# A change to a kernel

A Trainium2 kernel in raw Bass. Each change is traced through the code before it is run; then its result is given, and at the end why.

## The inputs

The reference program's inputs, by name, type and shape:

~~~text
x: float32 [6250, 256]
src: int32 [100000]
dst: int32 [100000]
L0_gnn_W_self: float32 [256, 256]
L0_gnn_W_neigh: float32 [256, 256]
L0_gnn_b: float32 [256]
L0_ffn_gamma: float32 [256]
L0_ffn_beta: float32 [256]
L0_ffn_Wr: float32 [256, 8]
L0_ffn_br: float32 [8]
L0_ffn_W1: float32 [8, 256, 512]
L0_ffn_b1: float32 [8, 512]
L0_ffn_W2: float32 [8, 512, 256]
L0_ffn_b2: float32 [8, 256]
~~~

## The kernel

This version passes the check below. Parts that the changes do not touch are left out, as marked.

~~~python
import math
from contextlib import ExitStack
import concourse.bass as bass
from concourse import mybir
P = 128
F32 = mybir.dt.float32
I32 = mybir.dt.int32
U32 = mybir.dt.uint32
ALU = mybir.AluOpType
ACT = mybir.ActivationFunctionType
AX = mybir.AxisListType
EPS = 1e-5
GT = 4
GS = 4
# ... lines 15 to 17 left out
XF = 3
XP = 6
XR = 10
XW = 3
XY = 6
CONSTS = 18
# ... lines 24 to 29 stand in the diff
TILE_GAP = 1.75
BLOCK_STEPS = {"turn": (0, 0), "copy": (1, 0), "product": (2, 1), "x1": (3, 1), "root": (3, 1), "normal": (4, 2),
# ... lines 32 to 34 left out
TILE_STEPS = {"turn": (0, 0), "copy": (1, 0), "hidden": (2, 1), "bias": (3, 1), "gelu": (3, 1), "result": (4, 2),
              "weigh": (5, 2), "add": (9, 5)}
DENSE_STEPS = {"hidden": 0, "bias": 1, "gelu": 1, "result": 2, "sum": 3}
def plan(NB, NG, NE):
    done_at = []
# ... lines 40 to 43 left out
    late = NB - 3
    block_at = {step: [] for step in BLOCK_STEPS}
# ... lines 46 to 54 left out
        for step, at in BLOCK_STEPS.items():
            block_at[step].append(first + at[n >= late])
    placed = [n + 1 - sum(d <= n for d in DENSE_BLOCKS) for n in range(NB)]
    lists = []
# ... lines 59 to 61 left out
    runs, tight, list_of = [], [], []
    at = 0.0
# ... lines 64 to 67 left out
    at = 0.0
    for c, (n, upto) in enumerate(lists):
        ready = max(block_at["scatter"][n], block_at["list"][n]) + 2
        for j in range(len(tight), upto):
# ... lines 72 to 74 left out
            at = max(at + (gap if tight[-1] else TILE_GAP), ready)
            list_of.append(c)
            runs.append((at + TILE_STEPS["hidden"][tight[-1]], True, j))
    order = []
    dense_at = {step: [] for step in DENSE_STEPS}
    tile_at = {step: [] for step in TILE_STEPS}
    slot = 0
    for at, is_tile, i in sorted(runs):
        slot = max(slot + 1, math.ceil(at))
        order.append((is_tile, i))
        if is_tile:
            for step, off in TILE_STEPS.items():
                tile_at[step].append(slot - TILE_STEPS["hidden"][tight[i]] + off[tight[i]])
        else:
# ... lines 89 to 95 stand in the diff
    NT = src.shape[1]
    NG = NT // GT
    DK = D // P
    NE, _, H = w1.shape
    HK = H // P
    R = D + 2
    NJ_ALL = (2 * NP + NE * (P - 1)) // P
    CAP = NP + P
# ... lines 104 to 120 stand in the diff
                   for i in range(UNITS - 1))
# ... lines 122 to 127 stand in the diff
    unchecked = {"skip_runtime_bounds_check_because": "worked out on the chip from node numbers, within these bounds"}
    with ExitStack() as ctx:
        def sb(name, shape, dt=F32):
            return ctx.enter_context(nc.sbuf_tensor(name, shape, dt))
        def sem(name):
            return ctx.enter_context(nc.semaphore(name))
        bank = [ctx.enter_context(nc.psum_tensor(f"bank{i}", [P, 512], F32)) for i in range(8)]
        turned_b, hidden_b, result_b, sums_b, product_b, small_b = bank[2:8]
# ... lines 136 to 139 left out
        w1_of = [heap[:, behind + s * DK * H:behind + (s + 1) * DK * H].rearrange("p (k h) -> p k h", k=DK) for s in range(XW)]
# ... lines 141 to 143 left out
        agg = sb("agg", [P, NB + 1, D + 1])
        ring = sb("ring", [P, GS * GT, D + 1])
        onehot = sb("onehot", [P, GS, GT, P])
# ... lines 147 to 157 left out
        upper = sb("upper", [P, P])
# ... lines 159 to 165 stand in the diff
        signs = sb("signs", [P, 2])
        eps_1 = sb("eps_1", [P, 1])
        eps_2 = sb("eps_2", [P, 1])
        empty_row = sb("empty_row", [P, R])
        src_sb = sb("src_sb", [P, NT], I32)
# ... lines 171 to 177 stand in the diff
        in_first = sb("in_first", [P, NG])
        base_f = in_first[0:1, :]
        in_second = sb("in_second", [P, NG])
        n_missed = sb("n_missed", [P, 2])
        missed_i = sb("missed_i", [1, 1], I32)
# ... lines 183 to 188 left out
        xf = [sb(f"xf{s}", [P, D]) for s in range(XF)]
        ff = [sb(f"ff{s}", [P, D]) for s in range(XF)]
        rows = [sb(f"rows{s}", [P, 2, R]) for s in range(XP)]
# ... lines 192 to 212 left out
        fresh = sb("fresh", [1, NE])
        upto = sb("upto", [1, NE + 1])
        handed = sb("handed", [1, NE])
# ... lines 216 to 218 left out
        list_f = sb("list_f", [1, 2, NJ_ALL])
        list_i = sb("list_i", [1, NJ_ALL, 2], I32)
# ... lines 221 to 229 stand in the diff
        y_out = [inside[:, s * D:(s + 1) * D] for s in range(in_scratch)] + [sb(f"y_out{s}", [P, D]) for s in range(in_scratch, XY)]
        small_in, dst_in, src_in, w2_in, b_in = (sem(n) for n in ("small_in", "dst_in", "src_in", "w2_in", "b_in"))
        x_in = [sem(f"x_in{c}") for c in range(LC_N)]
        consts, agg_zero, ring_ones = (sem(n) for n in ("consts", "agg_zero", "ring_ones"))
        var_ready, root_ready, stats_ready, feat_ready = (sem(n) for n in ("var_ready", "root_ready", "stats_ready", "feat_ready"))
        table_out = sem("table_out")
        trash_out = sem("trash_out")
        base_ready, base_bc, miss_sum, miss_bc, miss_ready = (
# ... lines 238 to 240 left out
        hot_ready, summed, added = (sem(n) for n in ("hot_ready", "summed", "added"))
        m_idx, m_gathered, m_hot, m_sum, m_add, edges_done = (
            sem(n) for n in ("m_idx", "m_gathered", "m_hot", "m_sum", "m_add", "edges_done"))
        gate_pe, gate_act, gate_dve, gate_pool, gate_sp = (sem(f"gate_{n}") for n in ("pe", "act", "dve", "pool", "sp"))
        class Pass:
            def __init__(self, name, planned):
                self.planned = planned
                def one(n):
                    return sem(f"{name}_{n}")
                def ring_of(n, depth):
                    return [sem(f"{name}_{n}{s}") for s in range(depth if planned else 1)]
# ... lines 252 to 274 left out
                self.hidden = one("hidden")
                self.biased = one("biased")
# ... lines 277 to 283 stand in the diff
                self.c_choose = one("c_choose")
                self.c_place = one("c_place")
# ... lines 286 to 292 stand in the diff
            def nth(self, n):
                return rank[n] if self.planned else n
            def unit(self, j):
                return unit_of_tile[j] if self.planned else j
            def slot(self, n, depth):
                return n % depth if self.planned else 0
            def use(self, n, depth):
                return n // depth + 1 if self.planned else n + 1
            def freed(self, n, depth):
                return max(n - depth + 1, 0) if self.planned else n
# ... lines 303 to 308 stand in the diff
            return t[bass.ds(b * P, P), :]
        def blocks_in(t, step, ahead=0):
            return [n for n in range(NB) if block_at[step][n] - ahead == t]
        def routed_in(t, step):
            return [n for n in blocks_in(t, step) if n < LAST and n not in DENSE_BLOCKS]
        def tiles_in(t, step, ahead=0):
# ... lines 315 to 322 stand in the diff
        @block.sync
        def _(sp):
            def hold(s, v):
                if isinstance(v, int) and v == 0:
                    return
                sp.wait_ge(s, v)
                if not isinstance(v, int):
                    sp.sem_inc(gate_sp, 1)
# ... lines 331 to 347 left out
            sp.wait_ge(consts, CONSTS)
            sp.dma_start(out[NP:NP + P, :], empty_row[:, 0:D]).then_inc(trash_out, 16)
            sp.dma_start(rows_tab[NE * CAP:NE * CAP + P, :], empty_row[:, :]).then_inc(trash_out, 16)
# ... lines 351 to 364 stand in the diff
                        sp.wait_ge(S.scattered[m % XP], 32 * (m // XP + 1))
                else:
                    sp.wait_ge(S.scattered[0], 32 * (n + 1))
            def close_lists(S, n_lists):
                sp.wait_ge(S.listed, n_lists)
                for e0 in range(0, NE, 4):
                    ends = load_values(mybir.EngineType.SP, end_i[0:1, e0:e0 + 4], NE * CAP - P, **unchecked)
                    for end in ends:
                        sp.dma_start(rows_tab[bass.ds(end, P), :], empty_row[:, :]).then_inc(S.ends_out, 16)
# ... lines 374 to 381 stand in the diff
                w = unit_of_dense[u] % XW
                hold(main.hidden, main.freed(unit_of_dense[u], XW))
                for k in range(DK):
# ... lines 385 to 391 stand in the diff
                w = S.slot(S.unit(j), XW)
                hold(S.hidden, S.freed(S.unit(j), XW))
                e, = load_values(mybir.EngineType.SP, list_i[0:1, bass.ds(j, 1), 0], NE - 1, **unchecked)
                for k in range(DK):
                    sp.dma_start(w1_of[w][:, k, :], w1[bass.ds(e, 1), k * P:(k + 1) * P, :].rearrange("o p h -> p (o h)")).then_inc(S.w1_in[w], 16)
            load_nodes(main, 0, NB - 1)
            seen = -1
            for t in range(END):
                if t in range(1, 2 * HK, 2):
                    k = t // 2
                    sp.wait_ge(summed, t)
                    sp.dma_start(w2_sb[:, k, :, :], w2[:, k * P:(k + 1) * P, :].rearrange("e p d -> p e d")).then_inc(w2_in, 16)
                if t == 2 * HK + 1:
# ... lines 405 to 412 stand in the diff
                for u in early_in(t, "hidden", 2):
                    load_early_w1(u)
                for u in early_in(t, "sum", -1):
# ... lines 416 to 447 stand in the diff
                load_w1_of(again, 0)
# ... lines 449 to 454 stand in the diff
                if isinstance(v, int) and v == 0:
                    return
                pool.wait_ge(s, v)
                if not isinstance(v, int):
                    pool.sem_inc(gate_pool, 1)
            precise = {"allow_small_or_imprecise_dtypes": True}
# ... lines 461 to 467 stand in the diff
            pool.memset(signs[:, 0:1], 0.5).then_inc(consts, 1)
            pool.memset(signs[:, 1:2], -0.5).then_inc(consts, 1)
# ... lines 470 to 476 stand in the diff
            pool.wait_ge(consts, 1)
            pool.affine_select(out=ident[:, :], in_=ones[:, :], compare_op=ALU.is_equal, fill=0.0,
                               base=0, pattern=[[-1, P]], channel_multiplier=1).then_inc(consts, 1)
            pool.affine_select(out=upper[:, :], in_=ones[:, :], compare_op=ALU.is_gt, fill=0.0,
                               base=0, pattern=[[1, P]], channel_multiplier=-1).then_inc(consts, 1)
# ... lines 482 to 485 left out
            def gather(t):
# ... lines 487 to 489 left out
                for i in range(GT):
                    k = g * GT + i
                    pool.indirect_dma_start(ring[:, q * GT + i, 0:D], None, x if t < RAW else table,
                                            bass.IndirectOffsetOnAxis(src_sb[:, k:k + 1], 0)).then_inc(gathered[q], 16)
            def scatter_rows(S, n):
                s = S.slot(S.nth(n), XP)
                hold(S.second, S.nth(n) + 1)
                hold(S.rows_set, S.nth(n) + 1)
# ... lines 498 to 514 stand in the diff
            pool.wait_ge(ring_ones, 1)
            for c in range(LC_N - 2):
                if c < RAW:
                    gather(c)
# ... lines 519 to 539 stand in the diff
                    pool.wait_ge(m_idx, t + 1)
                    pool.sem_inc(gate_pool, 1)
                    pool.indirect_dma_start(ring[:, 0, 0:D], None, table,
                                            bass.IndirectOffsetOnAxis(idx[:, 0:1], 0)).then_inc(m_gathered, 16)
# ... lines 544 to 554 stand in the diff
                if isinstance(v, int) and v == 0:
                    return
                act.wait_ge(s, v)
                if not isinstance(v, int):
                    act.sem_inc(gate_act, 1)
# ... lines 560 to 626 left out
            def copy_row(S, j):
# ... lines 628 to 631 left out
                for k in range(DK):
                    last = act.activation(row_t[s][:, k, :], turned_b[:, k * P:(k + 1) * P], ACT.Identity,
                                          bias=gb_sb[:, 1, k:k + 1], scale=gb_sb[:, 0, k:k + 1])
                last.then_inc(S.row_copied, 1)
# ... lines 636 to 639 left out
# ... lines 640 to 645 stand in the diff
# ... lines 646 to 657 left out
                for n in blocks_in(t, "root"):
# ... lines 659 to 664 stand in the diff
# ... lines 665 to 680 left out
        def _(pe):
            def hold(s, v):
                if isinstance(v, int) and v == 0:
                    return
                pe.wait_ge(s, v)
                if not isinstance(v, int):
                    pe.sem_inc(gate_pe, 1)
# ... lines 688 to 756 left out
            def count(S, c, n):
                pe.wait_ge(S.acc_set, S.nth(n) + 1)
                if c:
                    pe.wait_ge(S.listed, c)
                issued["count"] += 1
                pe.matmul(small_b[0:1, D + 32:D + 32 + NE], ones[:, 0:1], placed_so_far[:, :], start=True, stop=True).then_inc(S.counted, 1)
# ... lines 763 to 828 left out
            for t in range(END):
# ... lines 830 to 837 left out
                for j in tiles_in(t, "hidden"):
# ... lines 839 to 862 left out
                if t == 3:
                    pe.wait_ge(miss_sum, 1)
                    pe.matmul(small_b[0:1, 0:1], n_missed[:, 0:1], ones[:, 0:1], start=True, stop=True).then_inc(miss_bc, 1)
# ... lines 866 to 877 stand in the diff
# ... lines 878 to 896 left out
        def _(dve):
            def hold(s, v):
                if isinstance(v, int) and v == 0:
                    return
                dve.wait_ge(s, v)
                if not isinstance(v, int):
                    dve.sem_inc(gate_dve, 1)
            links = [0]
            def link(ins):
                links[0] += 1
                ins.then_inc(chain, 1)
                dve.wait_ge(chain, links[0])
# ... lines 909 to 956 left out
            def one_hots(t):
                g, q = NG - 1 - t, t % GS
                if t >= GS:
                    dve.wait_ge(summed, t - GS + 1)
# ... lines 961 to 964 left out
# ... lines 965 to 980 stand in the diff
# ... lines 981 to 989 left out
# ... lines 990 to 998 stand in the diff
                    f, g = NB - 1 - n, NG - 1 - done_at[n]
                    last = dve.tensor_copy(claim[:, f - 1:f], block_i[:, g:g + 1])
# ... lines 1001 to 1028 left out
            def x1_sums(S, n):
                s, s2 = S.slot(n, XF), S.slot(n, 2)
                after = linker(S.c_sum, 2 * n, 2)
# ... lines 1032 to 1051 stand in the diff
                hold(S.scattered[p], 32 * (S.use(S.nth(n), XP) - 1))
                if S.planned and n - 1 in DENSE_BLOCKS:
                    hold(S.normal_turned, n)
                dve.tensor_scalar(rows[p][:, 0, 0:D], x1, nmv[s2][:, 0:1], nscale[s2][:, 0:1],
                                  ALU.subtract, ALU.mult).then_inc(S.normal, 1)
# ... lines 1057 to 1070 left out
            def slots(S, n, b):
# ... lines 1072 to 1075 left out
                after(dve.tensor_tensor(chosen_place[:, :, :], choice[s2][:, :, :],
                                        places[:, :].unsqueeze(1).broadcast_to([P, 2, NE]), ALU.mult))
# ... lines 1078 to 1084 stand in the diff
            def hand_out(S, c, first, upto_n, whole):
                k = upto_n - first
# ... lines 1087 to 1092 stand in the diff
                else:
# ... lines 1094 to 1109 left out
                after(dve.tensor_reduce(list_f[:, 1, 0:k], reach[:, 0:k, :], AX.X, ALU.add))
# ... lines 1111 to 1116 stand in the diff
                hold(S.result, S.freed(u, 2))
# ... lines 1118 to 1120 left out
                                  ALU.add).then_inc(S.biased, 1)
# ... lines 1122 to 1128 stand in the diff
                dve.tensor_scalar(y[:, :], y[:, :], row[S.slot(j, XR)][:, D:D + 1], None, ALU.mult).then_inc(S.y_set, 1)
            dense_hidden_b, dense_result_b = (hidden_b, bank[0]), (result_b, bank[1])
            def dense_shares(n, first):
# ... lines 1132 to 1137 left out
                after(dve.tensor_scalar(spread[0][:, :], choice[s][:, 0, :], two_shares[:, 0:1], None, ALU.mult))
# ... lines 1139 to 1145 stand in the diff
                                         op0=ALU.mult, op1=ALU.add).then_inc(d_sum, 1)
                dve.wait_ge(d_sum, 2 * u + 1)
                dve.wait_ge(main.result, unit_of_dense[u] + 1)
                dve.scalar_tensor_tensor(out=y, in0=result_b[:, 0:D], scalar=spread[1][:, e:e + 1], in1=y,
                                         op0=ALU.mult, op1=ALU.add).then_inc(d_sum, 1)
            def dense_bias(e):
                if e == 0:
                    dve.wait_ge(main.result, UNITS)
                if e >= 2:
                    dve.wait_ge(d_result, e - 1)
                dve.wait_ge(d_hidden, e + 1)
# ... lines 1157 to 1163 stand in the diff
                dve.wait_ge(d_sum, 2 * (EARLY + e) + 1)
                dve.wait_ge(d_result, e + 1)
                dve.scalar_tensor_tensor(out=y, in0=dense_result_b[e % 2][:, 0:D], scalar=spread[1][:, e:e + 1], in1=y,
                                         op0=ALU.mult, op1=ALU.add).then_inc(d_sum, 1)
            of_tile, window_of = {}, {}
            for t in range(END):
# ... lines 1170 to 1181 left out
                if t == 3:
# ... lines 1183 to 1189 stand in the diff
                    if u == 0:
                        dve.wait_ge(b_in, 32)
                    hidden_bias(main, unit_of_dense[u], u % NE)
                for j in tiles_in(t, "bias"):
                    dve.wait_ge(main.listed, list_of[j] + 1)
                    of_tile[j] = expert(j)
                    hidden_bias(main, main.unit(j), of_tile[j])
                for n in blocks_in(t, "list"):
# ... lines 1198 to 1203 stand in the diff
                    choose(main, n)
                for e in dense_in(t):
                    dense_bias(e)
                    if e == 0:
# ... lines 1208 to 1213 stand in the diff
                    if u % NE == 0:
# ... lines 1215 to 1218 left out
                if 1 <= t <= NG:
                    hold(main.sums_turned, len([n for n in range(LAST) if block_at["turn"][n] <= t]))
# ... lines 1221 to 1241 stand in the diff
                def finish_again(n):
# ... lines 1243 to 1255 left out
                dve.wait_ge(again.listed, 1)
# ... lines 1257 to 1262 stand in the diff
    import concourse.bacc as bacc
# ... lines 1264 to 1269 left out
        whole = np.full(e_pad, fill, a.dtype)
# ... lines 1271 to 1291 left out
~~~

## The check

Each version is built for the chip and then run in the instruction-level simulator with its race detector on. The run must end, and the outputs must be finite and agree with the reference within bounds. A version can fail by a data race, a semaphore race, a deadlock, NaN or inf, wrong values, a read of memory that it has not written, or a refusal by the build. The simulator fills memory that was never written with NaN and refuses most reads of bytes that still belong to an earlier tile.

## Change 1, to the kernel above

~~~diff
--- before.py
+++ after.py
@@ -24,6 +24,8 @@
 RAW = 4
 DENSE_BLOCKS = (0, 3, 6, 9)
 DENSE_GAP = (1.25, 2.4)
+MERGE_CLAIMS = ((32, 12), (40, 16), (46, 24))
+MERGE_BUFFERS = 5
 FIRST_LIST = 8
 LIST_STEP = 4
 FINISH_GAP = 3.45
@@ -89,7 +91,16 @@
             for step, off in DENSE_STEPS.items():
                 dense_at[step].append(slot + off)
     tile_at["add"] = [max(tile_at["add"][:j + 1]) for j in range(len(tight))]
-    return done_at, block_at, dense_at, lists, tile_at, list_of, order
+    merges = []
+    at = 0
+    for n, upto in (*MERGE_CLAIMS, (NB - 2, NB - 2)):
+        c = [n for n, _ in lists].index(n)
+        at = max(at, tile_at["add"][lists[c][1] - 1] + 4)
+        for m in range(len(merges) and merges[-1][0] + 1, upto + 1):
+            if m not in DENSE_BLOCKS:
+                merges.append((m, c, at if c < len(lists) - 1 and at < NG else None))
+                at += 2
+    return done_at, block_at, dense_at, lists, tile_at, list_of, order, merges
 def build(nc, x, src, dst, w_self, w_neigh, b_gnn, gamma, beta, w_r, b_r, w1, b1, w2, b2, out):
     NP, D = x.shape
     NB = NP // P
@@ -104,17 +115,19 @@
     first_of = [sum(CHUNKS[:c]) for c in range(len(CHUNKS) + 1)]
     LC_N = len(CHUNKS)
     assert first_of[-1] == NB and NG % GS == 0 and NJ_ALL <= P and DK == 2 and NE == 8
-    done_at, block_at, dense_at, lists, tile_at, list_of, order = plan(NB, NG, NE)
+    done_at, block_at, dense_at, lists, tile_at, list_of, order, merges = plan(NB, NG, NE)
     NJ = len(list_of)
     EARLY = NE * len(DENSE_BLOCKS)
     UNITS = EARLY + NJ
+    merge_buffer = [i % 2 if at is not None else i % MERGE_BUFFERS for i, (n, c, at) in enumerate(merges)]
+    merge_use = [merge_buffer[:i].count(merge_buffer[i]) for i in range(len(merges))]
+    STAGE_MERGES = len([at for n, c, at in merges if at is not None])
     unit_of_tile = [order.index((True, j)) for j in range(NJ)]
     unit_of_dense = [order.index((False, u)) for u in range(EARLY)]
     rank = [n - sum(d < n for d in DENSE_BLOCKS) for n in range(NB)]
     for d, n in enumerate(DENSE_BLOCKS):
         assert dense_at["sum"][NE * d] < block_at["choose"][n + 2]
         assert d < 1 or dense_at["hidden"][NE * d - 1] <= block_at["copy_normal"][n]
-        assert d < 2 or dense_at["sum"][NE * (d - 1) - 1] < block_at["x1"][n]
     for step, of_tile in (("hidden", "hidden"), ("bias", "bias"), ("gelu", "gelu"), ("result", "result"), ("sum", "weigh")):
         slots_of = [tile_at[of_tile][i] if is_tile else dense_at[step][i] for is_tile, i in order]
         assert all(slots_of[i] < slots_of[i + 1] or order[i][0] and order[i + 1][0] and slots_of[i] == slots_of[i + 1]
@@ -122,6 +135,7 @@
     DENSE = max(block_at["router"][NB - 1], tile_at["hidden"][-1] + 1)
     END = max(tile_at["add"][-1] + 1, DENSE + NE + 1)
     table = nc.dram_tensor("feature_table", [NP, D], F32, kind="Internal").ap()
+    node_rows = nc.dram_tensor("node_rows", [2 * NP + P, D], F32, kind="Internal").ap()
     rows_tab = nc.dram_tensor("expert_rows", [NE * CAP + P, R], F32, kind="Internal").ap()
     def load_values(engine, row, most, **check):
         return nc.values_load_multi_w_load_instructions(row, engines=[engine], min_val=0, max_val=most, **check)[1]
@@ -159,7 +173,7 @@
         ones = sb("ones", [P, P])
         iota = sb("iota", [P, P])
         iota_p = sb("iota_p", [P, 1])
-        node_i = sb("node_i", [P, NB], I32)
+        node_i = sb("node_i", [P, NB, 2], I32)
         caps = sb("caps", [P, NE + 1])
         rows_128 = sb("rows_128", [1, P])
         half = sb("half", [P, 2])
@@ -171,7 +185,6 @@
         dst_i = sb("dst_i", [P, NT], I32)
         inside = sb("inside", [P, NT])
         target = sb("target", [P, NT])
-        missed = sb("missed", [P, NT])
         idx = sb("idx", [P, 1], I32)
         base_i = sb("base_i", [P, NG], I32)
         block_i = sb("block_i", [1, NG], I32)
@@ -221,9 +234,14 @@
         end_i = sb("end_i", [1, NE], I32)
         spread = [sb(f"spread{c}", [P, NE]) for c in range(2)]
         two_shares = sb("two_shares", [P, 2])
-        acc = [dst_i[:, a * D:(a + 1) * D].bitcast(F32) for a in range(2)]
-        dense_t = dst_i[:, 2 * D:2 * D + DK * P].bitcast(F32).rearrange("p (k t) -> p k t", k=DK)
+        dense_t = dst_i[:, 0:DK * P].bitcast(F32).rearrange("p (k t) -> p k t", k=DK)
         assert 2 * D + DK * P <= NT
+        pair = sb("pair", [P, 2 * D])
+        ring_flat = ring[:, :, :].rearrange("p a b -> p (a b)")
+        merge_b = [dst_i[:, DK * P:DK * P + 2 * D].bitcast(F32), pair[:, :]]
+        merge_b += [ring_flat[:, k * 2 * D:(k + 1) * 2 * D] for k in range(MERGE_BUFFERS - 2)]
+        snap = sb("snap", [1, len(MERGE_CLAIMS), NE])
+        late = sb("late", [1, len(MERGE_CLAIMS) + 1])
         row = [sb(f"row{s}", [P, R]) for s in range(XR)]
         row_t = [sb(f"row_t{s}", [P, DK, P]) for s in range(2)]
         in_scratch = NT // D
@@ -277,7 +295,7 @@
                 self.gelu = one("gelu")
                 self.result = one("result")
                 self.y_set = one("y_set")
-                self.y_added = one("y_added")
+                self.y_put = ring_of("y_put", 2)
                 self.c_degree = one("c_degree")
                 self.c_sum = one("c_sum")
                 self.c_scale = one("c_scale")
@@ -286,7 +304,6 @@
                 self.c_list = one("c_list")
                 self.c_y = one("c_y")
                 self.node_in = ring_of("node_in", XF)
-                self.x1_out = ring_of("x1_out", XF)
                 self.scattered = ring_of("scattered", XP)
                 self.row_in = ring_of("row_in", XR)
                 self.w1_in = ring_of("w1_in", XW)
@@ -303,6 +320,9 @@
         main, again = Pass("p", True), Pass("r", False)
         d_hidden, d_biased, d_gelu, d_result, d_sum, d_share, d_out = (
             sem(n) for n in ("d_hidden", "d_biased", "d_gelu", "d_result", "d_sum", "d_share", "d_out"))
+        halved, merged = sem("halved"), sem("merged")
+        merge_sems = [(s, 16) for s in x_in] + [(sem(f"merge_out{k}"), 0) for k in range(2 * MERGE_BUFFERS - len(x_in))]
+        merge_in, merge_out = merge_sems[:MERGE_BUFFERS], merge_sems[MERGE_BUFFERS:]
         LAST = NB - 1
         block = ctx.enter_context(nc.Block())
         def nodes(t, b):
@@ -315,8 +335,18 @@
             return [j for j in range(NJ) if tile_at[step][j] - ahead == t]
         def early_in(t, step, ahead=0):
             return [u for u in range(EARLY) if dense_at[step][u] - ahead == t]
-        def stores_of(slot, n):
-            return len([m for m in range(n + 1) if m % XF == slot and m not in DENSE_BLOCKS])
+        def merges_in(t, ahead=0):
+            return [i for i in range(STAGE_MERGES) if merges[i][2] - ahead == t]
+        def merges_beside(e):
+            return range(STAGE_MERGES + 3 * e, min(STAGE_MERGES + 3 * (e + 1), len(merges)))
+        def tiles_put(hold, S, count):
+            if S.planned:
+                for k in range(2):
+                    hold(S.y_put[k], 16 * ((count + 1 - k) // 2))
+            else:
+                hold(S.y_put[0], 16 * count)
+        def x1_of(S, n):
+            return agg[:, NB - 1 - n, 0:D] if S.planned else agg[:, bass.ds(n, 1), 0:D].rearrange("p o d -> p (o d)")
         def dense_in(t):
             return [e for e in range(NE) if DENSE + e == t]
         list_at = {n: c for c, (n, upto_n) in enumerate(lists)}
@@ -351,14 +381,25 @@
             sp.wait_ge(table_out, 16 * LC_N)
             def load_nodes(S, n, b):
                 s = S.slot(n, XF)
-                hold(S.normal, S.freed(n, XF))
-                hold(S.x1_out[s], 16 * (stores_of(s, n - 1) if S.planned else n))
+                hold(S.x1_set, S.freed(n, XF))
                 sp.dma_start(xf[s][:, :], nodes(x, b)).then_inc(S.node_in[s], 16)
                 sp.dma_start(ff[s][:, :], nodes(table, b)).then_inc(S.node_in[s], 16)
-            def store_x1(S, n, b):
-                s = S.slot(n, XF)
-                hold(S.x1_set, n + 1)
-                sp.dma_start(nodes(out, b), xf[s][:, :]).then_inc(S.x1_out[s], 16)
+            def load_pair(i):
+                n, c, at = merges[i]
+                k = merge_buffer[i]
+                if k >= 2:
+                    sp.wait_ge(summed, NG)
+                out_sem, base = merge_out[k]
+                sp.wait_ge(out_sem, base + 16 * merge_use[i])
+                tiles_put(hold, main, lists[c][1])
+                b = NB - 1 - n
+                in_sem, _ = merge_in[k]
+                sp.dma_start(merge_b[k], node_rows[2 * P * b:2 * P * (b + 1), :].rearrange("(p c) d -> p (c d)", c=2)).then_inc(in_sem, 16)
+            def store_merged(i):
+                k = merge_buffer[i]
+                sp.wait_ge(merged, i + 1)
+                out_sem, _ = merge_out[k]
+                sp.dma_start(nodes(out, NB - 1 - merges[i][0]), merge_b[k][:, 0:D]).then_inc(out_sem, 16)
             def all_placed(S, n):
                 if S.planned:
                     for m in range(max(rank[n] - XP + 1, 0), rank[n] + 1):
@@ -374,8 +415,7 @@
                 sp.wait_ge(S.ends_out, 16 * NE)
             def load_w1(e):
                 w = (UNITS + e) % XW
-                hold(main.hidden, min(UNITS + e - XW + 1, UNITS))
-                hold(d_hidden, max(e - XW + 1, 0))
+                hold(main.hidden, UNITS + e - XW + 1)
                 for k in range(DK):
                     sp.dma_start(w1_of[w][:, k, :], w1[e, k * P:(k + 1) * P, :]).then_inc(main.w1_in[w], 16)
             def load_early_w1(u):
@@ -385,7 +425,7 @@
                     sp.dma_start(w1_of[w][:, k, :], w1[u % NE, k * P:(k + 1) * P, :]).then_inc(main.w1_in[w], 16)
             def load_rows(S, j):
                 s = S.slot(j, XR)
-                hold(S.y_added, 16 * S.freed(j, XR))
+                tiles_put(hold, S, S.freed(j, XR))
                 at, = load_values(mybir.EngineType.SP, list_i[0:1, bass.ds(j, 1), 1], NE * CAP, **unchecked)
                 sp.dma_start(row[s][:, :], rows_tab[bass.ds(at, P), :]).then_inc(S.row_in[s], 16)
             def load_w1_of(S, j):
@@ -405,8 +445,10 @@
                     sp.wait_ge(summed, t)
                     sp.dma_start(b1_sb[:, :, :], b1).then_inc(b_in, 16)
                     sp.dma_start(b2_sb[:, :, :], b2.broadcast_to([P, NE * D]).rearrange("p (e d) -> p e d", e=NE)).then_inc(b_in, 16)
-                for n in routed_in(t, "store"):
-                    store_x1(main, n, NB - 1 - n)
+                for i in merges_in(t, -1):
+                    store_merged(i)
+                for i in merges_in(t, 2):
+                    load_pair(i)
                 for n in blocks_in(t, "turn", 2):
                     if n:
                         load_nodes(main, n, NB - 1 - n)
@@ -416,32 +458,40 @@
                     if u % NE == NE - 1:
                         d = u // NE
                         sp.wait_ge(d_sum, 2 * (u + 1))
-                        sp.dma_start(nodes(out, NB - 1 - DENSE_BLOCKS[d]), acc[d % 2]).then_inc(d_out, 16)
+                        sp.dma_start(nodes(out, NB - 1 - DENSE_BLOCKS[d]), x1_of(main, DENSE_BLOCKS[d])).then_inc(d_out, 16)
                 for j in tiles_in(t, "hidden", 2):
                     load_w1_of(main, j)
                 for j in tiles_in(t, "turn", 2):
                     c = list_of[j]
                     if c > seen:
+                        sp.wait_ge(trash_out, 32)
                         all_placed(main, lists[c][0])
                         if c == len(lists) - 1:
                             close_lists(main, c + 1)
                         sp.wait_ge(main.listed, c + 1)
                         seen = c
                     load_rows(main, j)
-            for e in range(NE):
+            for e in range(XW):
                 load_w1(e)
+            for i in range(STAGE_MERGES, len(merges) + 3):
+                if i < len(merges):
+                    load_pair(i)
+                if i >= STAGE_MERGES + 3:
+                    store_merged(i - 3)
             sp.wait_ge(d_sum, 2 * (EARLY + NE))
-            sp.dma_start(nodes(out, 0), xf[LAST % XF][:, :]).then_inc(d_out, 16)
+            sp.dma_start(nodes(out, 0), agg[:, 0, 0:D]).then_inc(d_out, 16)
+            for k, (out_sem, base) in enumerate(merge_out):
+                sp.wait_ge(out_sem, base + 16 * merge_buffer.count(k))
             sp.wait_ge(trash_out, 32)
             sp.wait_ge(d_out, 16 * (len(DENSE_BLOCKS) + 1))
+            sp.wait_ge(miss_ready, 1)
             n_miss = sp.value_load(missed_i[0:1, 0:1], min_val=0, max_val=2 * NT * P)
             with sp.If(n_miss > 0):
+                sp.dma_start(dst_i[:, :], dst).then_inc(dst_in, 16)
                 sp.wait_ge(edges_done, 1)
                 load_nodes(again, 0, 0)
-                store_x1(again, 0, 0)
                 with sp.Fori(1, NB) as n:
                     load_nodes(again, n, n)
-                    store_x1(again, n, n)
                 all_placed(again, NB - 1)
                 close_lists(again, 1)
                 load_rows(again, 0)
@@ -449,6 +499,17 @@
                 with sp.Fori(1, NJ_ALL) as j:
                     load_rows(again, j)
                     load_w1_of(again, j)
+                def merge_again(n):
+                    in_sem, _ = merge_in[0]
+                    out_sem, base = merge_out[0]
+                    sp.dma_start(merge_b[0], node_rows[bass.ds(n * (2 * P), 2 * P), :].rearrange("(p c) d -> p (c d)", c=2)).then_inc(in_sem, 16)
+                    hold(merged, n + (len(merges) + 1))
+                    sp.dma_start(nodes(out, n), merge_b[0][:, 0:D]).then_inc(out_sem, 16)
+                    hold(out_sem, n * 16 + (base + 16 * (merge_buffer.count(0) + 1)))
+                sp.wait_ge(again.y_put[0], 16 * NJ_ALL)
+                merge_again(0)
+                with sp.Fori(1, NB) as n:
+                    merge_again(n)
         @block.gpsimd
         def _(pool):
             def hold(s, v):
@@ -461,7 +522,7 @@
             pool.memset(ones[:, :], 1.0).then_inc(consts, 1)
             pool.iota(iota[:, :], [[1, P]], base=0, channel_multiplier=0, **precise).then_inc(consts, 1)
             pool.iota(iota_p[:, :], [[0, 1]], base=0, channel_multiplier=1, **precise).then_inc(consts, 1)
-            pool.iota(node_i[:, :], [[P, NB]], base=0, channel_multiplier=1).then_inc(consts, 1)
+            pool.iota(node_i[:, :, :], [[2 * P, NB], [1, 2]], base=0, channel_multiplier=2).then_inc(consts, 1)
             pool.iota(caps[:, :], [[CAP, NE + 1]], base=0, channel_multiplier=0, **precise).then_inc(consts, 1)
             pool.iota(rows_128[:, :], [[P, P]], base=0, channel_multiplier=0, **precise).then_inc(consts, 1)
             pool.memset(half[:, :], 0.5).then_inc(consts, 1)
@@ -470,7 +531,7 @@
             pool.memset(eps_1[:, :], EPS).then_inc(consts, 1)
             pool.memset(eps_2[:, :], EPS * EPS).then_inc(consts, 1)
             pool.memset(empty_row[:, 0:D + 1], 0.0).then_inc(consts, 1)
-            pool.iota(empty_row[:, D + 1:R].bitcast(I32), [[0, 1]], base=NP, channel_multiplier=1).then_inc(consts, 1)
+            pool.iota(empty_row[:, D + 1:R].bitcast(I32), [[0, 1]], base=2 * NP, channel_multiplier=1).then_inc(consts, 1)
             pool.memset(placed_so_far[:, :], 0.0).then_inc(consts, 1)
             pool.memset(handed[:, :], 0.0).then_inc(consts, 1)
             pool.memset(upto[:, :], 0.0).then_inc(consts, 1)
@@ -498,17 +559,19 @@
                 for c in range(2):
                     pool.indirect_dma_start(rows_tab, bass.IndirectOffsetOnAxis(slot_i[s][:, c:c + 1], 0),
                                             rows[s][:, c, :], None).then_inc(S.scattered[s], 16)
-            def x1_stored(S, n):
+            def put_rows(S, j):
                 if S.planned:
-                    for s in range(XF):
-                        pool.wait_ge(S.x1_out[s], 16 * stores_of(s, n))
+                    hold(S.y_put[j % 2], 16 * (j // 2))
                 else:
-                    pool.wait_ge(S.x1_out[0], 16 * (n + 1))
-            def add_rows(S, j):
-                hold(S.y_added, 16 * j)
+                    hold(S.y_put[0], 16 * j)
                 hold(S.y_set, j + 1)
-                pool.indirect_dma_start(out, bass.IndirectOffsetOnAxis(row[S.slot(j, XR)][:, D + 1:R].bitcast(I32), 0),
-                                        y_out[S.slot(j, XY)][:, :], None, compute_op=ALU.add).then_inc(S.y_added, 16)
+                pool.indirect_dma_start(node_rows, bass.IndirectOffsetOnAxis(row[S.slot(j, XR)][:, D + 1:R].bitcast(I32), 0),
+                                        y_out[S.slot(j, XY)][:, :], None).then_inc(S.y_put[S.slot(j, 2)], 16)
+            def add_pair(i):
+                k = merge_buffer[i]
+                in_sem, base = merge_in[k]
+                pool.wait_ge(in_sem, base + 16 * (merge_use[i] + 1))
+                pool.tensor_tensor(merge_b[k][:, 0:D], merge_b[k][:, 0:D], merge_b[k][:, D:2 * D], ALU.add).then_inc(halved, 1)
             cleared = NB + 1 - (LC_N - 2) * LC
             clear(0, cleared)
             pool.wait_ge(src_in, 16)
@@ -519,21 +582,20 @@
                 pool.wait_ge(stats_ready, c + 2)
                 clear(cleared + c * LC, cleared + (c + 1) * LC)
             pool.wait_ge(table_out, 16 * LC_N)
-            seen = -1
             for t in range(END):
                 if RAW <= t < NG:
                     gather(t)
                 for n in routed_in(t, "scatter"):
                     scatter_rows(main, n)
                 for j in tiles_in(t, "add"):
-                    if list_of[j] > seen:
-                        seen = list_of[j]
-                        x1_stored(main, lists[seen][0])
-                        pool.wait_ge(trash_out, 32)
-                    add_rows(main, j)
-            pool.wait_ge(main.y_added, 16 * NJ)
+                    put_rows(main, j)
+            for i in range(STAGE_MERGES, len(merges)):
+                add_pair(i)
+            pool.wait_ge(miss_ready, 1)
             n_miss = pool.value_load(missed_i[0:1, 0:1], min_val=0, max_val=2 * NT * P)
             with pool.If(n_miss > 0):
+                pool.wait_ge(dst_in, 32)
+                pool.memset(ring[:, 0, D:D + 1], 1.0).then_inc(ring_ones, 1)
                 with pool.Fori(0, NT) as t:
                     pool.wait_ge(m_sum, NB * t + 1)
                     pool.tensor_copy(idx[:, 0:1], src_sb[:, bass.ds(t, 1)]).then_inc(m_idx, 1)
@@ -544,11 +606,10 @@
                 scatter_rows(again, 0)
                 with pool.Fori(1, NB) as n:
                     scatter_rows(again, n)
-                x1_stored(again, NB - 1)
-                add_rows(again, 0)
+                put_rows(again, 0)
                 with pool.Fori(1, NJ_ALL) as j:
-                    add_rows(again, j)
-                pool.wait_ge(again.y_added, 16 * NJ_ALL)
+                    put_rows(again, j)
+                pool.wait_ge(again.y_put[0], 16 * NJ_ALL)
         @block.scalar
         def _(act):
             def hold(s, v):
@@ -640,6 +701,11 @@
             def dense_gelu(e):
                 act.wait_ge(d_biased, e + 1)
                 act.activation(hid[e % 2], hid[e % 2], ACT.Gelu).then_inc(d_gelu, 1)
+                if e + XW < NE:
+                    w = (UNITS + e) % XW
+                    act.wait_ge(d_hidden, e + 1)
+                    for k in range(DK):
+                        act.dma_start(w1_of[w][:, k, :], w1[e + XW, k * P:(k + 1) * P, :]).then_inc(main.w1_in[w], 16)
             for t in range(END):
                 for n in blocks_in(t, "copy"):
                     copy_sums(main, n)
@@ -659,6 +725,7 @@
                     root(main, n)
                 for n in routed_in(t, "second"):
                     second_row(main, n)
+            act.wait_ge(miss_ready, 1)
             n_miss = act.value_load(missed_i[0:1, 0:1], min_val=0, max_val=2 * NT * P)
             with act.If(n_miss > 0):
                 act.wait_ge(edges_done, 1)
@@ -866,12 +933,13 @@
             pe.wait_ge(miss_ready, 1)
             n_miss = pe.value_load(missed_i[0:1, 0:1], min_val=0, max_val=2 * NT * P)
             with pe.If(n_miss > 0):
+                pe.wait_ge(ring_ones, 2)
                 with pe.Fori(0, NT) as t:
                     pe.wait_ge(m_gathered, 16 * (t + 1))
                     pe.sem_inc(gate_pe, 1)
                     with pe.Fori(0, NB) as w:
                         pe.wait_ge(m_hot, NB * t + w + 1)
-                        pe.wait_ge(m_add, NB * t + w + 1)
+                        pe.wait_ge(m_add, NB * t + w + 2)
                         pe.matmul(bank[0][:, 0:D + 1], onehot[:, 0, 0, :], ring[:, 0, :],
                                   start=True, stop=True).then_inc(m_sum, 1)
                 pe.wait_ge(edges_done, 1)
@@ -965,16 +1033,15 @@
             dve.wait_ge(consts, CONSTS)
             link(dve.tensor_copy(base_i[:, :], product_b[:, 0:NG]))
             by_group = inside[:, :].rearrange("p (g t) -> p g t", t=GT)
-            low = missed[:, :].bitcast(I32)
-            dve.tensor_scalar(low, dst_i[:, :], P - 1, None, ALU.bitwise_and)
             link(dve.tensor_tensor(by_group, dst_i[:, :].rearrange("p (g t) -> p g t", t=GT),
                                    base_i[:, :].unsqueeze(2).broadcast_to([P, NG, GT]), ALU.subtract))
+            dve.tensor_scalar(dst_i[:, :], dst_i[:, :], P - 1, None, ALU.bitwise_and)
             link(dve.tensor_scalar(target[:, :], inside[:, :], float(P), None, ALU.is_lt))
             link(dve.scalar_tensor_tensor(out=inside[:, :], in0=inside[:, :], scalar=0.0, in1=target[:, :],
                                           op0=ALU.is_ge, op1=ALU.mult))
             raw_scales(0)
             raw_scales(1)
-            link(dve.scalar_tensor_tensor(out=target[:, :], in0=low, scalar=1.0, in1=inside[:, :],
+            link(dve.scalar_tensor_tensor(out=target[:, :], in0=dst_i[:, :], scalar=1.0, in1=inside[:, :],
                                           op0=ALU.add, op1=ALU.mult))
             link(dve.tensor_scalar(target[:, :], target[:, :], -1.0, None, ALU.add))
             one_hots(0)
@@ -990,9 +1057,6 @@
             def claims():
                 link(dve.tensor_scalar(inside[:, :], inside[:, :], -1.0, 1.0, ALU.mult, ALU.add))
                 link(dve.tensor_reduce(n_missed[:, 0:1], inside[:, :], AX.X, ALU.add))
-                link(dve.scalar_tensor_tensor(out=missed[:, :], in0=dst_i[:, :], scalar=1.0, in1=inside[:, :],
-                                              op0=ALU.add, op1=ALU.mult))
-                link(dve.tensor_scalar(missed[:, :], missed[:, :], -1.0, None, ALU.add))
                 link(dve.tensor_reduce(fine[:, 0:1], down, AX.X, ALU.add))
                 link(dve.tensor_tensor(n_missed[0:1, 0:1], n_missed[0:1, 0:1], fine[:, 0:1], ALU.add))
                 for n in range(NB - 1):
@@ -1032,20 +1096,14 @@
                 hold(S.produced, n + 1)
                 after(dve.scalar_tensor_tensor(out=xf[s][:, :], in0=product_b[:, D:2 * D], scalar=ninv[s2][:, 0:1], in1=xf[s][:, :],
                                                op0=ALU.mult, op1=ALU.add))
-                x1 = xf[s][:, :]
-                if S.planned and n in DENSE_BLOCKS:
-                    d = DENSE_BLOCKS.index(n)
-                    x1 = acc[d % 2]
-                    hold(d_out, 16 * max(d - 1, 0))
+                x1 = x1_of(S, n)
                 dve.tensor_tensor(x1, xf[s][:, :], product_b[:, 0:D], ALU.add).then_inc(S.x1_set, 1)
                 hold(S.x1_set, n + 1)
                 after(dve.bn_stats(nstats[s2][:, :], x1))
                 dve.bn_aggr(nmv[s2][:, :], nstats[s2][:, :]).then_inc(S.moments, 1)
             def normal(S, n):
                 s2, p = S.slot(n, 2), S.slot(S.nth(n), XP)
-                x1 = xf[S.slot(n, XF)][:, :]
-                if S.planned and n in DENSE_BLOCKS:
-                    x1 = acc[DENSE_BLOCKS.index(n) % 2]
+                x1 = x1_of(S, n)
                 after = linker(S.c_scale, n, 1)
                 hold(S.root, n + 1)
                 after(dve.reciprocal(nscale[s2][:, :], nscale[s2][:, :]))
@@ -1078,7 +1136,7 @@
                 dve.tensor_tensor(placed_so_far[:, :], placed_so_far[:, :], both[s2][:, :], ALU.add).then_inc(S.acc_set, 1)
                 after(dve.tensor_reduce(slot_f[:, :], chosen_place[:, :, :], AX.X, ALU.add))
                 dve.tensor_copy(slot_i[s][:, :], slot_f[:, :])
-                dve.tensor_copy(rows[s][:, :, D + 1].bitcast(I32), node_i[:, bass.ds(b, 1)].broadcast_to([P, 2]))
+                dve.tensor_copy(rows[s][:, :, D + 1].bitcast(I32), node_i[:, bass.ds(b, 1), :].rearrange("p o c -> p (o c)"))
                 hold(S.shared, n + 1)
                 dve.scalar_tensor_tensor(out=rows[s][:, :, D], in0=signs[:, :], scalar=share[s2][:, 0:1], in1=half[:, :],
                                          op0=ALU.mult, op1=ALU.add).then_inc(S.rows_set, 1)
@@ -1087,6 +1145,8 @@
                 after = linker(S.c_list, 12 * c, 12)
                 dve.wait_ge(S.counted, c + 1)
                 counts = small_b[0:1, D + 32:D + 32 + NE]
+                if S.planned and lists[c][0] in [m for n, m in MERGE_CLAIMS]:
+                    dve.tensor_copy(snap[:, [m for n, m in MERGE_CLAIMS].index(lists[c][0]), :], counts)
                 if whole:
                     dve.tensor_tensor(end_i[:, :], counts, caps[0:1, 0:NE], ALU.add)
                     after(dve.tensor_scalar(full_i[:, :], counts, float(P - 1), None, ALU.add))
@@ -1111,6 +1171,22 @@
                 after(dve.scalar_tensor_tensor(out=list_f[:, 1, 0:k], in0=rows_128[:, 0:k], scalar=tile_0[:, 0:1], in1=list_f[:, 1, 0:k],
                                                op0=ALU.add, op1=ALU.add))
                 dve.tensor_scalar(list_i[:, first:upto_n, 1], list_f[:, 1, 0:k], float(NE * CAP), None, ALU.min).then_inc(S.listed, 1)
+            def merge_claim(k):
+                link(dve.scalar_tensor_tensor(out=fresh[:, :], in0=handed[:, :], scalar=float(P), in1=snap[:, k, :],
+                                              op0=ALU.mult, op1=ALU.is_lt))
+                link(dve.tensor_reduce(late[:, k:k + 1], fresh[:, :], AX.X, ALU.add))
+                if k == len(MERGE_CLAIMS) - 1:
+                    link(dve.tensor_reduce(late[:, k + 1:k + 2], late[:, 0:k + 1], AX.X, ALU.add))
+                    dve.tensor_tensor(missed_i[:, :], late[:, k + 1:k + 2], n_missed[0:1, 1:2], ALU.add).then_inc(miss_ready, 1)
+            def add_pair(i):
+                k = merge_buffer[i]
+                in_sem, base = merge_in[k]
+                dve.wait_ge(in_sem, base + 16 * (merge_use[i] + 1))
+                dve.tensor_tensor(merge_b[k][:, 0:D], merge_b[k][:, 0:D], merge_b[k][:, D:2 * D], ALU.add).then_inc(halved, 1)
+            def add_x1(i):
+                m = merge_b[merge_buffer[i]][:, 0:D]
+                dve.wait_ge(halved, i + 1)
+                dve.tensor_tensor(m, m, x1_of(main, merges[i][0]), ALU.add).then_inc(merged, 1)
             def expert(j):
                 return load_values(mybir.EngineType.DVE, list_i[0:1, bass.ds(j, 1), 0], NE - 1, **unchecked)[0]
             def hidden_bias(S, u, e):
@@ -1122,7 +1198,7 @@
             def weighted(S, j, e):
                 y = y_out[S.slot(j, XY)]
                 after = linker(S.c_y, j, 1)
-                hold(S.y_added, 16 * S.freed(j, XY))
+                tiles_put(hold, S, S.freed(j, XY))
                 hold(S.result, S.unit(j) + 1)
                 after(dve.tensor_tensor(y[:, :], result_b[:, 0:D], b2_sb[:, bass.ds(e, 1), :].rearrange("p o d -> p (o d)"),
                                         ALU.add))
@@ -1139,7 +1215,7 @@
                 after(dve.scalar_tensor_tensor(out=spread[1][:, :], in0=choice[s][:, 1, :], scalar=two_shares[:, 1:2],
                                                in1=spread[0][:, :], op0=ALU.mult, op1=ALU.add))
             def early_sum(u):
-                y, e = acc[u // NE % 2], u % NE
+                y, e = x1_of(main, DENSE_BLOCKS[u // NE]), u % NE
                 if u:
                     dve.wait_ge(d_sum, 2 * u)
                 dve.scalar_tensor_tensor(out=y, in0=b2_sb[:, e, :], scalar=spread[1][:, e:e + 1], in1=y,
@@ -1157,7 +1233,7 @@
                 dve.tensor_tensor(hid[e % 2], dense_hidden_b[e % 2][:, :].rearrange("p (k t) -> p k t", k=HK),
                                   b1_sb[:, e, :].unsqueeze(2).broadcast_to([P, HK, P]), ALU.add).then_inc(d_biased, 1)
             def dense_sum(e):
-                y = xf[LAST % XF][:, :]
+                y = x1_of(main, LAST)
                 dve.wait_ge(d_sum, 2 * (EARLY + e))
                 dve.scalar_tensor_tensor(out=y, in0=b2_sb[:, e, :], scalar=spread[1][:, e:e + 1], in1=y,
                                          op0=ALU.mult, op1=ALU.add).then_inc(d_sum, 1)
@@ -1183,7 +1259,7 @@
                     claims()
                 if t == 5:
                     dve.wait_ge(miss_bc, 1)
-                    dve.tensor_copy(missed_i[:, :], small_b[0:1, 0:1]).then_inc(miss_ready, 1)
+                    link(dve.tensor_copy(n_missed[0:1, 1:2], small_b[0:1, 0:1]))
                 for n in blocks_in(t, "normal"):
                     normal(main, n)
                 for u in early_in(t, "bias"):
@@ -1198,6 +1274,8 @@
                     if n in list_at:
                         c = list_at[n]
                         hand_out(main, c, lists[c - 1][1] if c else 0, lists[c][1], c == len(lists) - 1)
+                        if n in [n for n, m in MERGE_CLAIMS]:
+                            merge_claim([n for n, m in MERGE_CLAIMS].index(n))
                 for n in routed_in(t, "slots"):
                     slots(main, n, NB - 1 - n)
                 for n in blocks_in(t, "choose"):
@@ -1208,6 +1286,8 @@
                         dense_shares(LAST, 3 * len(DENSE_BLOCKS))
                 for e in dense_in(t - 1):
                     dense_sum(e)
+                    for i in merges_beside(e):
+                        add_x1(i)
                 for n in blocks_in(t, "x1"):
                     x1_sums(main, n)
                 for u in early_in(t, "sum"):
@@ -1221,21 +1301,31 @@
                     add_sums(t - 1, window_of.pop(t - 1))
                 for n in blocks_in(t, "turn"):
                     degrees(main, n, NB - 1 - n)
+                for i in merges_in(t):
+                    add_pair(i)
+                    add_x1(i)
+            for i in range(min(STAGE_MERGES + 3 * NE, len(merges)), len(merges)):
+                add_x1(i)
             n_miss = dve.value_load(missed_i[0:1, 0:1], min_val=0, max_val=2 * NT * P)
             with dve.If(n_miss > 0):
-                dve.wait_ge(main.y_added, 16 * NJ)
+                dve.wait_ge(dst_in, 32)
+                dve.tensor_copy(target[:, :], dst_i[:, :])
+                for b in range(NB):
+                    last = dve.memset(agg[:, b, :], 0.0)
+                last.then_inc(m_add, 1)
+                dve.wait_ge(m_add, 2)
                 with dve.Fori(0, NT) as t:
                     with dve.Fori(0, NB) as w:
                         dve.wait_ge(m_sum, NB * t + w + 1)
-                        dve.tensor_scalar(onehot[:, 0, 0, :], iota[:, :], missed[:, bass.ds(t, 1)], None,
+                        dve.tensor_scalar(onehot[:, 0, 0, :], iota[:, :], target[:, bass.ds(t, 1)], None,
                                           ALU.is_equal).then_inc(m_hot, 1)
                         dve.wait_ge(m_hot, NB * t + w + 1)
-                        m = missed[:, bass.ds(t, 1)]
+                        m = target[:, bass.ds(t, 1)]
                         dve.tensor_scalar(m, m, float(-P), None, ALU.add)
                         dve.wait_ge(m_sum, NB * t + w + 2)
                         a = agg[:, bass.ds(w, 1), :].rearrange("p o d -> p (o d)")
                         dve.tensor_tensor(a, a, bank[0][:, 0:D + 1], ALU.add).then_inc(m_add, 1)
-                        dve.wait_ge(m_add, NB * t + w + 2)
+                        dve.wait_ge(m_add, NB * t + w + 3)
                 dve.memset(placed_so_far[:, :], 0.0)
                 dve.memset(handed[:, :], 0.0).then_inc(edges_done, 1)
                 dve.wait_ge(edges_done, 1)
@@ -1257,6 +1347,16 @@
                 tile_again(0)
                 with dve.Fori(1, NJ_ALL) as j:
                     tile_again(j)
+                def merge_again(n):
+                    in_sem, base = merge_in[0]
+                    m = merge_b[0]
+                    hold(in_sem, n * 16 + (base + 16 * (merge_buffer.count(0) + 1)))
+                    dve.tensor_tensor(m[:, 0:D], m[:, 0:D], m[:, D:2 * D], ALU.add).then_inc(halved, 1)
+                    hold(halved, n + (len(merges) + 1))
+                    dve.tensor_tensor(m[:, 0:D], m[:, 0:D], x1_of(again, n), ALU.add).then_inc(merged, 1)
+                merge_again(0)
+                with dve.Fori(1, NB) as n:
+                    merge_again(n)
 def kernel(x, src, dst, L0_gnn_W_self, L0_gnn_W_neigh, L0_gnn_b, L0_ffn_gamma, L0_ffn_beta, L0_ffn_Wr, L0_ffn_br,
            L0_ffn_W1, L0_ffn_b1, L0_ffn_W2, L0_ffn_b2):
     import numpy as np
~~~

### Trace

1. Hunks in order.
- Constants and `plan`: add `MERGE_CLAIMS`, `MERGE_BUFFERS` and `merges`.
- `build` head: adds `merge_buffer`, `merge_use`, `STAGE_MERGES`; drops one assert.
- DRAM: adds `node_rows` [2NP+P, D].
- SBUF: `node_i` gains a pair axis; `missed` and `acc` go; `pair`, `snap`, `late` and `merge_b` (over `dst_i`, `pair`, `ring`) come.
- Semaphores: `y_put` replaces `y_added`; `x1_out` goes; `halved`, `merged`, `merge_in`, `merge_out` come, the last two partly reusing `x_in`.
- SP: loads pairs and stores merged blocks; loads only the first three dense W1 slices.
- Pool: plain scatter instead of accumulate; late pair adds.
- ACT: loads dense W1 slices 3 to 7.
- PE: `m_add` offset by one more; waits `ring_ones` 2.
- DVE: x1 kept in `agg`; claims, merges and a redo path from zero.

2. Indices. `node_i` is 2·128·b + 2p + c. `load_pair` reads rows 2P·b to 2P·(b+1) as `(p c) d -> p (c d)`, so partition p receives rows 2Pb+2p and 2Pb+2p+1 side by side. These agree. Padding goes to 2NP+p, up to 2NP+127, inside 2NP+P rows. `rows[s][:, :, D + 1]` is [P, 2], as is the rearranged `node_i` operand. Every routed node scatters both its rows, and merges skip `DENSE_BLOCKS` and stop at NB-2, so each row read has a writer.

3. Are the pairs complete when read? `load_pair` waits `tiles_put(hold, main, lists[c][1])`. For count 5 that is 48 on `y_put[0]` and 32 on `y_put[1]`: tiles 0, 2, 4 and 1, 3. Put j first waits 16·(j//2) on its own semaphore, so each semaphore has one DMA in flight and no intermediate sum can satisfy a wait. That the handed tiles cover block m is tested by `merge_claim`: handed·128 < snap marks lateness and triggers the redo. `snap` 0, 1, 2 are written by the lists at 12, 16 and 24, before 32, 40 and 46. The lines that form `lists` are left out, so membership of 46 is not visible.

4. Do two scatters in flight touch the same bytes? Put j+1 waits for put j-1, `y_set` j+2 and its row data; none implies put j is complete. Real destinations are unique, one per node and choice. Padding is different: `close_lists` writes `empty_row` behind every expert, so partial tiles of adjacent experts both name row 2NP+0. Tiles beyond the lists read `NE*CAP` and name all 128 trash rows. The Trainium skill's DMA page says that two DMAs through one queue are not ordered in their writes. The overlap is real, but only in rows that no instruction reads. Values are safe: the weight of an empty row is 0.0. Whether the detector resolves index-dependent offsets is not printed, so this stays open as the chief risk.

5. Merge buffers. Buffers 0 and 1 lie in `dst_i` columns 256 to 767 (D = 256) and in `pair`; `dense_t` takes columns 0 to 255, disjoint. `dst_i` was last read when `target` was formed, before any tile exists. Buffers 2 to 4 cover 3·512 = 1536 of the 16·257 = 4112 ring columns, and `load_pair` waits `summed` NG, so no gather or sum is left on the ring. Reuse: staged merges lie two slots apart, so merge i+2 loads at slot at+2 after merge i stores at at+1. From the sixth late load on, load i waits for the store of i-5, issued at SP iteration i-2. Closed by `sp.wait_ge(out_sem, base + 16 * merge_use[i])`.

6. Shared semaphores. `x_in` reaches 16 from its first load, hence base 16; at most one merge per buffer is in flight. `halved` is incremented by DVE for staged merges and by Pool for late ones. Could Pool's come early? SP issues the late loads only after every staged `store_merged` has waited `merged`, and Pool waits for that load. The increments are therefore ordered.

7. End of pipeline: can DVE block on a merge whose tiles it has yet to weigh? `add_x1` begins at t = DENSE+1, and DENSE is at least hidden[-1]+1. For a tight tile, weigh comes 2-1 = 1 slot after hidden, at or before DENSE; for a loose one 5-2 = 3 slots, at hidden+3, which could be DENSE+2 and would hang. `tight` is filled on left-out lines; the second tuple entry exists for the closing tiles, and the last tile is taken as tight. `dense_bias(0)` at DENSE waits `main.result` UNITS, whose PE step for a tight tile is at or before DENSE.

8. The remaining chain is acyclic. Dense W1 for e = 3 to 7 is issued by ACT after `d_hidden` e+1, so the matmul that read the slot has finished, and SP blocked in `store_merged` cannot starve it. `w1_in[w]` then has increments by SP followed by ACT, separated by PE's wait before `d_hidden`. `main.hidden` for e = 0, 1, 2 is UNITS-2, UNITS-1, UNITS, all reachable.

9. x1 in `agg`. The write follows `hold(S.produced, n + 1)`, a PE product that used the turned sums, so the transpose of that block is over. `xf` may be reloaded after `x1_set`, since `bn_stats`, `normal` and the dense sums now read `agg`. A later group adding into a finished block is what `claims` counts, and `agg` is zeroed in the redo. Dense blocks leave from `agg` after `d_sum`, and nothing in the main pass rewrites them.

10. In-place `bitwise_and` on `dst_i`: the subtract that reads `dst_i` is linked first, and later links precede its reader. `claims` no longer reads `dst_i`.

11. `missed_i` is now written at the last claim. SP, Pool and ACT gain `wait_ge(miss_ready, 1)`; PE already had it. DVE wrote it itself, with many chained waits between write and load. On the redo path `m_add` rises by one memset increment, and all its waits printed rise by one. `dst_in` 32 orders the `agg` clear and the ring memset after SP's final store waits.

12. Operand rules: Pool adds only SBUF operands; ACT issues plain DMAs, legal on HWDGE. DVE's x1 add reads one PSUM operand, `product_b`.

13. Weighing up: values, buffer reuse and waits close on printed lines. The riskiest access is the pair of scatters into trash rows of `node_rows`; the real rows are closed by `tiles_put`, the trash rows only by being unread. A loose last tile would be the second risk. The forecast is a narrow pass, with a data race as the likeliest failure.

Verdict before the run: it passes the check (chance of passing: 58 in 100).

### Result

The version failed with a data race.

~~~text
RaceCondition: Single-core race (core 0)
WRITE(node_rows) without proper synchronization with prior op WRITE(node_rows) that updates p_y_put1 to 640, but this WRITE only waited on p_y_put1 >= 624. Both are SDMA packets (numbered per (queue, engine) ring, over the whole run, in the order their producers registered them): prior is packet #919 on SWDGE queue 0 (qPoolDynamic) engine 8; current is packet #924 on SWDGE queue 0 (qPoolDynamic) engine 0: different SDMA engines of one queue, and nothing but a waited semaphore orders packets across engines. Remedy: wait the earlier DMA's semaphore before issuing the later one, or keep every pac [cut]
Prior Instruction I-6531 :  PL DMACopy out=[dt.float32@node_rows_set:[[256, 12672], [1, 256]]] in=[dt.float32@inside_set+256:[[784, 128], [1, 256]], dt.int32@row9_set+257:[[258, 128], [1, 1]], R[Pool_last_index_6529]] queue=qPoolDynamic mode=Copy oob_is_err=True cce_op=AluOpType.bypass single_packet=False ant_dge_precooked=False  update:S[p_y_put1]+=16
Current Instruction I-6549 :  PL DMACopy out=[dt.float32@node_rows_set:[[256, 12672], [1, 256]]] in=[dt.float32@inside_set+512:[[784, 128], [1, 256]], dt.int32@row0_set+257:[[258, 128], [1, 1]], R[Pool_last_index_6547]] queue=qPoolDynamic mode=Copy oob_is_err=True cce_op=AluOpType.bypass single_packet=False ant_dge_precooked=False  update:S[p_y_put0]+=16
~~~

## Trying a fix

Step 4 found it: `row9` and `p_y_put1` 640 are put 79, `row0` on `p_y_put0` is put 80, which waited for 624 only, so put 77. Trash rows overlap. Every put from `lists[-2][1]` on has to wait for its predecessor.

~~~diff
--- before.py
+++ after.py
@@ -563,4 +563,6 @@
                 if S.planned:
                     hold(S.y_put[j % 2], 16 * (j // 2))
+                    if j >= lists[-2][1]:
+                        hold(S.y_put[(j + 1) % 2], 16 * ((j + 1) // 2))
                 else:
                     hold(S.y_put[0], 16 * j)
~~~

Put 80 now waits for 640 on `y_put[1]`, and put 79, if in the last list, for 640 on `y_put[0]`. Both counts come from earlier puts, so no cycle arises. Earlier lists likely hold only full tiles with unique rows. The remaining risks are a first tile of the last list that lies after 80, which is unlikely, and a fault in the late merges or the redo path that this race hid. Chance of passing: 74 in 100.

The patched version passed the check.

The run confirms that waiting for the previous put from the last list on ends the race; it was not run on a chip. The patch cures the fault with a real wait and gives up the overlap of two puts in the last list. "Every put from `lists[-2][1]` on has to wait" is too strong: a put needs the extra wait only where its tile and the tile before it both hold padding rows. That earlier lists hold full tiles rests on left-out lines.

## Why change 1 failed

The rule comes from the message, as it puts it: nothing but a waited semaphore orders packets across engines of one queue; the Trainium skill's DMA page agrees that the same queue does not order the writes of separate DMAs, and says to wait on the first DMA's semaphore before issuing the second. Before the change, `hold(S.y_added, 16 * j)` made every put wait for all earlier ones.

If the rows are trash, a chip is not harmed: these are plain copies, and `load_pair` and `merge_again` read only below row 2NP. Only the checker objects.

The trace in hindsight. Step 4 found the mechanism, then left it open with "Whether the detector resolves index-dependent offsets is not printed", and step 13 treated the rows as closed "only by being unread". For the forecast the open question did not matter. A detector that resolves the indices sees the shared trash rows, and one that takes the whole of `node_rows` sees an overlap too. The patched version points to the first kind: its puts before the last list may still be two in flight, and it passed.

The check names a data race as a failure whatever the values are, and two unordered writes to the same DRAM rows are one. The printed `16 * (j // 2)`, the `empty_row` iota with `base=2 * NP`, the writes of `empty_row` behind each expert in `close_lists` and the removed `hold(S.y_added, 16 * j)` were enough to forecast the race.

The counts in steps 3 and 5 hold on recount. Step 8 mixes two indices: `dense_gelu(e)` waits `d_hidden` for e+1 and then loads slice e+3, so slices 3 to 7 wait for 1 to 5; its conclusion that the slot's reader has finished stands. Step 7's loose last tile is a condition on left-out lines; the patched version has the same lines there and did not hang.

To carry over. When a scatter that waited for every earlier one is split over two semaphores so that two may be in flight, look for destination rows that both can name, padding rows included. Two unordered writes to one row fail a race check even if nobody reads the row.
